# A change to a kernel

A Trainium2 kernel in raw Bass. Each change is traced through the code before it is run; then its result is given, and at the end why.

## The kernel

This version passes the check below. Parts that the changes do not touch are left out, as marked.

~~~python
import concourse.bass as bass
from concourse import mybir
from contextlib import ExitStack
FP32 = mybir.dt.float32
U32 = mybir.dt.uint32
BF16 = mybir.dt.bfloat16
ALU = mybir.AluOpType
ACT = mybir.ActivationFunctionType
AX = mybir.AxisListType
P = 128
D = 128
GRID = 8
PATCHES = GRID * GRID
SEQ = PATCHES + 1
PATCH = 28
IN_D = 3 * PATCH * PATCH
KT = IN_D // P
KR = IN_D - KT * P
H, DH = 8, 64
INNER = H * DH
CH = INNER // P
SCALE = DH ** -0.5
ORDER = 3
E0, E1 = 64, 8
CAPACITY = 128
F0, F1 = 512, 256
EPS = 1e-5
REGION = 66 * 128
BANK = 512
CHUNK_IMAGES = 8
ROW = 2 * D + 4
spent = []
def stage_scope(nc):
    ctx = ExitStack()
    def sb(name, shape, dt=FP32):
        return ctx.enter_context(nc.sbuf_tensor(name, shape, dt))
    def sem(name):
        spent.append(ctx.enter_context(nc.semaphore(name)))
        return spent[-1]
    return ctx, sb, sem
class FirstConstants:
    def __init__(self, ident, alpha_raw, alphas, asum, abv, bv_col, b_q, neg_b_q, mean_w, spread_w, center_w, dist_pair):
        self.ident, self.alpha_raw, self.alphas, self.asum, self.abv = ident, alpha_raw, alphas, asum, abv
        self.bv_col, self.b_q, self.neg_b_q = bv_col, b_q, neg_b_q
        self.mean_w, self.spread_w, self.center_w, self.dist_pair = mean_w, spread_w, center_w, dist_pair
def patch_embed(nc, images, x_main, x_tail, h, xn, ps, w_src, w_tok, b_tok, pos, cls, own_loads, later_loads, consts):
    n = CHUNK_IMAGES * PATCHES
    pairs = images // (2 * CHUNK_IMAGES)
    last_pair = pairs - 1
    half = P // 2
    HK = KT // 2
    TRI = 3
    SETS = HK // TRI
    RING = 9
    RT = 5
    COPIES = 11
    lo, hi = slice(0, half), slice(half, P)
    ctx, sb, sem = stage_scope(nc)
    with ctx:
        xb = sb("x_chunk", [P, RING, 4, n])
        xe = sb("x_ends", [P, 2, n])
        xd = sb("x_ends_gap", [half, 2, n])
        sums = sb("w_sums", [P, 5, HK, half])
        five_seven, three_seven, six, one, two_four, five = (
            sb(f"part_{c}", [P, n]) for c in ("57", "37", "6", "1", "24", "5"))
        tr = xn[:, 0:RT * 3 * n].rearrange("p (r q n) -> p r q n", r=RT, q=3)
        first_in = [sem(f"x_first_{i}") for i in range(2)]
        x_in = [sem(f"x_in_{i}") for i in range(RING)]
        end_in = [sem(f"x_end_in_{i}") for i in range(2)]
        w_in = [sem(f"w_in_{i}") for i in range(2 * SETS)]
        w_end_in, ends_clear, ends_used, gap_done = (sem("w_end_in"), sem("ends_clear"), sem("ends_used"),
                                                     sem("ends_gap"))
# ... lines 73 to 78 stand in the diff
                                                     sem("folded"))
        block = ctx.enter_context(nc.Block())
        def since(eng, sm, value):
            if value > 0:
                eng.wait_ge(sm, value)
        def x_ready(eng, m):
            eng.wait_ge(x_in[m % RING], 32 * (m // RING) + (32 if m % RING else 0))
        def x_at(m, q):
            return xb[:, m % RING, q, :]
        def own_tokens(c):
            return h[:, c * (CHUNK_IMAGES * SEQ):(c + 1) * (CHUNK_IMAGES * SEQ)]\
                .rearrange("p (b t) -> p b t", t=SEQ)[:, :, 1:SEQ]
        @block.sync
        def _(sp):
            def load_w(i):
                ks = slice(i * TRI, (i + 1) * TRI)
                sp.dma_start(w_tok[:, ks, :], w_src[:, ks, :]).then_inc(w_in[i], 16)
            for m in range(pairs * HK):
                p, k = divmod(m, HK)
                if p == 0 and k % TRI == 0:
                    load_w(k // TRI)
                    load_w(SETS + k // TRI)
                since(sp, step_done, m - RING + 1)
                for c in range(2):
                    both = x_main[2 * p + c:2 * p + c + 1].rearrange("o p (g k) n -> (o p) g k n", g=2)
                    sp.dma_start(xb[:, m % RING, c::2, :], both[:, :, k, :])\
                        .then_inc(first_in[c] if m == 0 else x_in[m % RING], 16)
                if k == TRI - 1:
                    if p == 0:
                        for r in range(2):
                            sp.dma_start(w_tok[r * half:(r + 1) * half, KT, :],
                                         w_src[0:half, KT, :]).then_inc(w_end_in, 16)
                        sp.wait_ge(ends_clear, 2)
                    since(sp, ends_used, p - 1)
                    for dst, c in ((xe[0:KR, p % 2, :], 0), (xe[half:half + KR, p % 2, :], 1), (xd[0:KR, p % 2, :], 1)):
                        sp.dma_start(dst, x_tail[2 * p + c:2 * p + c + 1, :, :].rearrange("o p n -> (o p) n"))\
                            .then_inc(end_in[p % 2], 16)
        @block.tensor
        def _(pe):
            def eight_products(p):
                base = 4 * (p % 2)
                for k in range(HK):
                    m = p * HK + k
                    if p == 0 and k % TRI == 0:
                        pe.wait_ge(w_in[k // TRI], 16)
                        pe.wait_ge(w_in[SETS + k // TRI], 16)
                    if m:
                        x_ready(pe, m)
                    for c in range(2):
                        if m == 0:
                            pe.wait_ge(first_in[c], 16)
                        for g in range(2):
                            last = nc.tensor.matmul(ps[:, base + c, :], w_tok[:, g * HK + k, :], x_at(m, 2 * g + c),
                                                    start=(k == 0 and g == 0), stop=False)
                    last.then_inc(step_done, 1)
                if p == 0:
                    pe.wait_ge(w_end_in, 32)
                pe.wait_ge(end_in[p % 2], 48 * (p // 2 + 1))
                for c in range(2):
                    rows = slice(c * half, (c + 1) * half)
                    last = nc.tensor.matmul(ps[:, base + c, :], w_tok[rows, KT, :], xe[rows, p % 2, :],
                                            start=False, stop=True)
                last.then_inc(tok_ps, 1)
            def seven_products(p, k):
                m = p * HK + k
                base = 4 * (p % 2)
                low_first = m % 2 == 0
                x_ready(pe, m)
                def product(bank, side, weights, moving, start=None, stop=None):
                    return nc.tensor.matmul(ps[side, base + bank, :], weights, moving,
                                            start=k == 0 if start is None else start,
                                            stop=k == HK - 1 if stop is None else stop)
                first, second, fourth = (tr[:, m % RT, i] for i in range(3))
                sides = ((0, lo), (1, hi)) if low_first else ((1, hi), (0, lo))
                for i, side in sides:
                    product(0, side, w_tok[:, (HK + k, k)[i], lo], x_at(m, (2, 0)[i]))
                t = m - HK + 1
                if k == 0 and p == 1:
                    pe.wait_ge(sums_done, 5 * SETS)
                pe.wait_ge(t_done[0], t)
                pe.wait_ge(t_done[1], t)
                for i, side in sides:
                    product(2, side, sums[:, i, k, :], (first, second)[i])
                pe.wait_ge(t_done[3], t)
                for i, side in sides:
                    product(1, side, sums[:, 3 + i, k, :], (x_at(m, 3), fourth)[i])
                pe.wait_ge(t_done[2], t)
                product(3, lo if low_first else hi, sums[:, 2, k, :], x_at(m, 1), start=k < 2, stop=k >= HK - 2)\
                    .then_inc(step_done, 1)
            def ends(p):
                base = 4 * (p % 2)
                pe.wait_ge(end_in[p % 2], 48 * (p // 2 + 1))
                pe.wait_ge(gap_done, p)
                for bank, side, rows, moving in ((0, lo, lo, xe), (1, hi, lo, xd), (1, lo, hi, xe), (3, hi, hi, xe)):
                    last = nc.tensor.matmul(ps[side, base + bank, :], w_tok[rows, KT, side], moving[rows, p % 2, :],
# ... lines 174 to 180 stand in the diff
                for k in range(HK):
# ... lines 182 to 189 stand in the diff
                return nc.scalar.activation(dst, src, ACT.Copy)
            def evict(p):
                a, b, c, d = (ps[:, 4 * (p % 2) + i, :] for i in range(4))
# ... lines 193 to 200 stand in the diff
                act.wait_ge(joined, 5 * (p - 1) + 3)
                copy(one[hi], three_seven[hi]).then_inc(u2_copied, 1)
            for dst, src in own_loads:
                act.dma_start(dst, src).then_inc(own_loaded, 16)
            act.wait_ge(own_loaded, 16 * len(own_loads))
            act.wait_ge(step_done, HK)
            for dst, src in later_loads:
                act.dma_start(dst, src).then_inc(later_loaded, 16)
            act.wait_ge(later_loaded, 16 * len(later_loads))
            nc.scalar.activation(consts.alphas[:, :, :], consts.alpha_raw, ACT.Gelu).then_inc(gelu_done, 1)
            act.wait_ge(gelu_done, 1)
# ... lines 212 to 217 stand in the diff
                pool.wait_ge(means_set, 1)
                pool.wait_ge(later_loaded, 16 * len(later_loads))
                nc.gpsimd.tensor_tensor(consts.center_w[:, :], consts.ident[:, :], consts.mean_w[:, :], ALU.subtract)\
                    .then_inc(folded_w, 1)
                nc.gpsimd.tensor_scalar(consts.neg_b_q[:, :], consts.b_q, -1.0, None, ALU.mult).then_inc(folded_w, 1)
                pool.wait_ge(gelu_done, 1)
                nc.gpsimd.tensor_tensor(consts.asum[:, :], consts.alphas[:, :, 0], consts.alphas[:, :, 1], ALU.add)\
                    .then_inc(asum_done, 1)
                pool.wait_ge(asum_done, 1)
                nc.gpsimd.tensor_tensor(consts.asum[:, :], consts.asum[:, :], consts.alphas[:, :, 2], ALU.add)\
                    .then_inc(asum_done, 1)
                pool.wait_ge(asum_done, 2)
                nc.gpsimd.tensor_tensor(consts.abv[:, :], consts.asum[:, :], consts.bv_col, ALU.mult)\
                    .then_inc(folded_w, 1)
            nc.gpsimd.memset(consts.mean_w[:, :], 1.0 / D).then_inc(means_set, 1)
            nc.gpsimd.memset(consts.spread_w[:, :], 1.0 / 32).then_inc(folded_w, 1)
            nc.gpsimd.memset(consts.dist_pair[:, :, :], 0.0).then_inc(folded_w, 1)
            fold_constants()
            pool.wait_ge(folded_w, 5)
        @block.vector
        def _(dve):
            hv = h[:, :].rearrange("p (b t) -> p b t", t=SEQ)
            def weight_sums(j):
                k1, k2 = slice(j * TRI, (j + 1) * TRI), slice(HK + j * TRI, HK + (j + 1) * TRI)
                dve.wait_ge(w_in[j], 16)
                dve.wait_ge(w_in[SETS + j], 16)
                w11, w21, w12, w22 = w_tok[:, k1, lo], w_tok[:, k1, hi], w_tok[:, k2, lo], w_tok[:, k2, hi]
                nc.vector.tensor_tensor(sums[:, 0, k1, :], w21, w22, ALU.add).then_inc(sums_done, 1)
                nc.vector.tensor_tensor(sums[:, 2, k1, :], w11, w21, ALU.subtract).then_inc(sums_done, 1)
                nc.vector.tensor_scalar(sums[:, 4, k1, :], w22, -1.0, None, ALU.mult).then_inc(sums_done, 1)
                dve.wait_ge(sums_done, 5 * j + 1)
                nc.vector.tensor_tensor(sums[:, 1, k1, :], sums[:, 0, k1, :], w11, ALU.subtract).then_inc(sums_done, 1)
                dve.wait_ge(sums_done, 5 * j + 4)
                nc.vector.tensor_tensor(sums[:, 3, k1, :], w12, sums[:, 1, k1, :], ALU.subtract).then_inc(sums_done, 1)
            def fourth_term(m):
                dve.wait_ge(t_done[1], m - HK + 1)
                nc.vector.tensor_tensor(tr[:, m % RT, 2], tr[:, m % RT, 1], x_at(m, 2), ALU.subtract)\
                    .then_inc(t_done[3], 1)
            def terms(m, behind):
                t = m - HK + 1
                x0, x1, x3 = (x_at(m, q) for q in (0, 1, 3))
                x_ready(dve, m)
                dve.wait_ge(step_done, m - RT + 1)
                nc.vector.tensor_tensor(tr[:, m % RT, 0], x1, x0, ALU.subtract).then_inc(t_done[0], 1)
                if behind:
                    fourth_term(m - 1)
                dve.wait_ge(t_done[0], t)
                nc.vector.tensor_tensor(tr[:, m % RT, 1], x3, tr[:, m % RT, 0], ALU.subtract).then_inc(t_done[1], 1)
                nc.vector.tensor_tensor(x1, x3, x1, ALU.subtract).then_inc(t_done[2], 1)
            def ends_gap(p):
                dve.wait_ge(end_in[p % 2], 48 * (p // 2 + 1))
                nc.vector.tensor_tensor(xd[:, p % 2, :], xe[lo, p % 2, :], xd[:, p % 2, :], ALU.subtract)\
                    .then_inc(gap_done, 1)
            def finish(c, src):
                nc.vector.scalar_tensor_tensor(
                    out=own_tokens(c), in0=src.rearrange("p (b t) -> p b t", t=PATCHES), scalar=b_tok[:, 0:1],
# ... lines 274 to 282 stand in the diff
                done = 5 * (p - 1)
                if part == 0:
                    dve.wait_ge(evicted, COPIES * p)
                    add(three_seven[:, :], three_seven[:, :], five_seven[:, :])
                elif part == 1:
                    add(six[:, :], six[:, :], one[:, :])
                elif part == 2:
                    dve.wait_ge(joined, done + 2)
                    add(three_seven[:, :], three_seven[:, :], six[:, :])
                elif part == 3:
                    dve.wait_ge(u2_copied, p)
                    add(one[:, :], one[:, :], two_four[:, :])
                elif part == 4:
                    add(three_seven[hi], three_seven[hi], five[hi])
                elif part == 5:
                    dve.wait_ge(joined, done + 4)
                    finish(2 * p, one[:, :])
                else:
                    dve.wait_ge(joined, done + 5)
                    finish(2 * p + 1, three_seven[:, :])
            nc.vector.memset(xe[:, :, :], 0.0).then_inc(ends_clear, 1)
            nc.vector.memset(xd[:, :, :], 0.0).then_inc(ends_clear, 1)
            for j in range(SETS):
                weight_sums(j)
            dve.wait_ge(sums_done, 5 * SETS)
# ... lines 308 to 314 stand in the diff
                if not skewed:
                    fourth_term(m)
                if p == 1 and k == 2:
                    finish_classic(0)
                if k == 5:
                    ends_gap(p)
                if p > 1 and k >= 7:
# ... lines 322 to 333 stand in the diff
        self.w, self.src, self.logit, self.prob, self.top = w, src, logit, prob, top
        self.rows = self.T * P
        self.groups = tokens // self.rows
        assert self.groups * self.rows == tokens
    def normed_groups(self, k, size):
        return -(-self.rows * (k + 1) // size)
    def at(self, g, size, lag=3):
        return [k for k in range(self.groups) if self.normed_groups(k, size) + lag - 1 == g]
    def logits_ps(self, ps, k):
        return ps[:, 2, 0:self.T * E0].rearrange("p (t e) -> p t e", e=E0)
    def highest(self, k):
        return self.top[:, k, :, 0].unsqueeze(2).to_broadcast([P, self.T, E0])
class Fold:
    def __init__(self, ident, w_v, scale, w_out, w_cls, left, right, wide, finish):
        self.ident, self.w_v, self.scale, self.w_out, self.w_cls = ident, w_v, scale, w_out, w_cls
        self.left, self.right, self.wide, self.finish = left, right, wide, finish
def layer_norm(nc, tag, tokens, h, xn, ps, center_w, mean_w, spread_w, loads=(), fold=None, stale=(), router=None):
    n = 208
    Q = 4
    QP = P // Q
    half = 2 * n
    groups = tokens // (Q * n)
    assert groups * Q * n == tokens
    SX = 4
    ctx, sb, sem = stage_scope(nc)
    with ctx:
        xc = sb(f"centered_{tag}", [P, SX, Q, n])
        sq = sb(f"squared_{tag}", [P, 2, Q, n])
        log_var = sb(f"log_variance_{tag}", [P, 2, n])
        rstd = sb(f"rstd_{tag}", [P, 2, n])
        eps = sb(f"eps_{tag}", [P, 1])
        eps_set = sem(f"eps_set_{tag}")
        center_ps, copied = sem(f"center_ps_{tag}"), sem(f"copied_{tag}_s")
        squared, var_ps = sem(f"squared_{tag}_s"), sem(f"var_ps_{tag}")
        log_done, rstd_done = sem(f"log_done_{tag}"), sem(f"rstd_done_{tag}")
        spread_ps, normed = sem(f"spread_ps_{tag}"), sem(f"normed_{tag}")
        if fold:
            wv_t = sb(f"wvT_{tag}", [P, CH, D])
            wvt_ps, wvt_sb, wide_ps = sem(f"wvT_ps_{tag}"), sem(f"wvT_sb_{tag}"), sem(f"folded_ps_{tag}")
            wcls_ps, wcls_sb = sem(f"w_cls_ps_{tag}"), sem(f"w_cls_sb_{tag}")
        if router:
            router_in = sem(f"router_in_{tag}")
            l_ps, l_copied = sem(f"logits_ps_{tag}"), sem(f"logits_copied_{tag}")
            top_done, below_done = sem(f"top_done_{tag}"), sem(f"below_done_{tag}")
        extra, banks = (3, 2) if router else (0, 3)
        block = ctx.enter_context(nc.Block())
        def since(eng, sm, value):
            if value > 0:
                eng.wait_ge(sm, value)
        if loads:
            loaded = sem(f"weights_in_{tag}")
            @block.sync
            def _(sp):
                if router:
                    sp.dma_start(router.w, router.src).then_inc(router_in, 16)
                for dst, src in loads:
                    sp.dma_start(dst, src).then_inc(loaded, 16)
                for sm in stale:
                    sp.sem_clear(sm)
                if router:
                    sp.wait_ge(router_in, 16)
                sp.wait_ge(loaded, 16 * len(loads))
        @block.tensor
        def _(pe):
            def center(g):
                for q in (2 * g, 2 * g + 1):
                    since(pe, copied, q + 1 - banks)
                    nc.tensor.matmul(ps[:, q % banks, 0:half], center_w[:, :], h[:, q * half:(q + 1) * half],
                                     start=True, stop=True).then_inc(center_ps, 1)
            def variance(g):
                pe.wait_ge(squared, g + 1)
                since(pe, log_done, g)
                for i in range(Q):
                    last = nc.tensor.matmul(ps[i * QP:(i + 1) * QP, 3, 0:n], mean_w[:, 0:QP],
                                            sq[:, g % 2, i, :], start=True, stop=True)
                last.then_inc(var_ps, 1)
            def spread(g):
                pe.wait_ge(rstd_done, g + 1)
                since(pe, normed, g)
                for i in range(Q):
# ... lines 414 to 488 left out
        def _(dve):
            nc.vector.memset(eps[:, :], EPS).then_inc(eps_set, 1)
            def copy(g):
                since(dve, squared, g - SX + 1)
                since(dve, normed, g - SX + 1)
                for q in (2 * g, 2 * g + 1):
                    dve.wait_ge(center_ps, q + 1)
                    nc.vector.tensor_copy(xc[:, g % SX, 2 * (q % 2):2 * (q % 2) + 2, :],
                                          ps[:, q % banks, 0:half].rearrange("p (i n) -> p i n", n=n)).then_inc(copied, 1)
# ... lines 498 to 509 left out
            for g in range(groups + 2 + extra):
                if g < groups:
                    copy(g)
# ... lines 513 to 524 left out
            if fold:
                dve.wait_ge(wide_ps, 1)
                fold.finish(ps[:, 1, 0:fold.wide]).then_inc(wcls_sb, 1)
# ... lines 528 to 540 left out
        self.before, self.all_ones = before, all_ones
# ... lines 542 to 551 left out
        self.j, self.even, self.fixed, self.pairs = j, j % 2 == 0, fixed, pairs
# ... lines 553 to 556 left out
def paced(eng, pairs, depth, step, unroll=4):
# ... lines 558 to 573 left out
def attention(nc, tag, images, h, xn, ps, ident, w_qkv, w_out, w_out_sw, b_out, b_q, b_k, w_cls, alphas,
              w_dist, dist, dist_pair, mean_w, route=None, blocks=None):
    masked = alphas is not None
    pairs, quads = images // 2, images // 4
# ... lines 578 to 583 left out
    ctx, sb, sem = stage_scope(nc)
    with ctx:
# ... lines 586 to 712 left out
        QK_BANK, R_BANK, T_BANK, V_BANK, C_BANK = (((6, 4, 5, 7), (4, 5), 2, 7, 7) if masked else
# ... lines 714 to 1108 left out
        def _(dve):
# ... lines 1110 to 1119 left out
            def probs_out(t):
# ... lines 1121 to 1124 left out
                src = ps[:, T_BANK, :].rearrange("p (c i q) -> p (c i) q", c=CH, i=2)
                out = pt[:, k].rearrange("p c i q -> p (c i) q")
                if masked:
                    upto(dve, tc_sb, t.h - (1 if t.even else 0), quads)
                    nc.vector.tensor_tensor(out[:, :, 1:SEQ], src, out[:, :, 0:1].to_broadcast([P, 2 * CH, PATCHES]),
                                            ALU.subtract).then_inc(t_sb, 1)
                else:
                    nc.vector.tensor_copy(out[:, :, 1:SEQ], src).then_inc(t_sb, 1)
# ... lines 1133 to 1149 left out
            done, loop = [0], [0]
            def number_of(t, n):
                return n if t.fixed else (t.g - LEAD) * PER_LOOP + n
            def chained(ins):
                done[0] += 1
                ins.then_inc(chain, 1)
                return done[0]
# ... lines 1157 to 1235 left out
            def weigh_choices(t):
# ... lines 1237 to 1240 left out
                after(t, done[0])
# ... lines 1242 to 1278 left out
            def find_blocks():
                def settle():
                    dve.wait_ge(chain, done[0])
# ... lines 1282 to 1326 left out
            if route:
# ... lines 1328 to 1334 left out
                dve.wait_ge(chain, done[0])
                chained(nc.vector.tensor_tensor(starts[:, :], starts[:, :], route.expert_ids[:, 1:E1 - 1], ALU.mult))
                dve.wait_ge(consts, 5 + E1 - 1)
            def step(t):
                if route and not t.fixed and t.j == 0:
                    loop[0] = done[0]
                if route and t.fixed and t.g == pairs // unroll and t.j == 0:
                    assert done[0] - loop[0] == PER_LOOP
                    done[0] += PER_LOOP * (pairs // unroll - LEAD - 1)
# ... lines 1344 to 1750 left out
    ctx, sb, sem = stage_scope(nc)
# ... lines 1752 to 1759 left out
        both = sb("both_choices", [P, 2, T + 1, E0], BF16)
# ... lines 1761 to 1945 left out
        self.nc, self.ps, self.ident, self.region = nc, ps, ident, region
# ... lines 1947 to 2018 left out
        nc, ps, blk, hid, xt, RB = self.nc, self.ps, self.blk, self.hid, self.xt, self.RB
# ... lines 2020 to 2055 left out
        nc, ps, hid, xt, wb, RW, WB = self.nc, self.ps, self.hid, self.xt, self.wb, self.RW, self.WB
# ... lines 2057 to 2085 left out
        nc, ps, hid, wb, blk, half_y, ys = self.nc, self.ps, self.hid, self.wb, self.blk, self.half_y, self.ys
# ... lines 2087 to 2132 left out
        ps = ctx.enter_context(nc.psum_tensor("ps", [P, 8, BANK], FP32))
        S = {}
# ... lines 2135 to 2294 left out
~~~

## The check

Each version is built for the chip and then run in the instruction-level simulator with its race detector on. The run must end, and the outputs must be finite and agree with the reference within bounds. A version can fail by a data race, a semaphore race, a deadlock, NaN or inf, wrong values, a read of memory that it has not written, or a refusal by the build. The simulator fills memory that was never written with NaN and refuses most reads of bytes that still belong to an earlier tile. The race detector takes semaphore waits and drains, with what follows from them, as order. Queue order serves between TensorE's matmuls and transposes, except in the row-tile case below; on another engine it does not order a compute instruction's write after an earlier compute instruction's read, whatever the distance. It also counts as data races, when nothing orders them, two engines on one PSUM bank and 32-partition quadrant, reads included; two matmuls from different row tiles of one tiling mode into one bank and quadrant; and two Pool instructions in which different Q7 cores both read or both write the same 16 partitions, the cores being counted from each operand's start partition. A wait on an engine's compute instruction covers its earlier compute instructions. Most reads of SBUF or PSUM bytes last written under another tensor's name are refused, padding included.

## Change 1, to the kernel above

~~~diff
--- before.py
+++ after.py
@@ -73,6 +73,7 @@
         sums_done, step_done, tok_ps = sem("w_sums_done"), sem("step_done"), sem("tok_ps")
         t_done = [sem(f"t{i}_done") for i in range(4)]
         evicted, joined, u2_copied = sem("parts_evicted"), sem("parts_joined"), sem("u2_copied")
+        own_copied = sem("parts_copied_dve")
         tok_done, cls_done = sem("tok_done"), sem("cls_done")
         own_loaded, later_loaded = sem("own_loaded"), sem("later_loaded")
         means_set, gelu_done, asum_done, folded_w = (sem("means_set"), sem("alphas_gelu"), sem("alpha_summed"),
@@ -174,7 +175,7 @@
                                             start=False, stop=False)
                 last.then_inc(ends_used, 1)
             eight_products(0)
-            for p in range(1, last_pair):
+            for p in range(1, pairs):
                 if p == 2:
                     pe.wait_ge(tok_done, 2)
                 since(pe, evicted, COPIES * (p - 2))
@@ -182,8 +183,6 @@
                     seven_products(p, k)
                     if k == 5 + p % 2:
                         ends(p)
-            pe.wait_ge(evicted, COPIES * (last_pair - 2))
-            eight_products(last_pair)
         @block.scalar
         def _(act):
             def copy(dst, src):
@@ -193,8 +192,14 @@
                 act.wait_ge(step_done, HK * (p + 1))
                 act.wait_ge(tok_done, 2 * p)
                 for dst, src in ((three_seven[lo], b[lo]), (three_seven[hi], d[hi]),
-                                 (five_seven[lo], c[lo]), (five_seven[hi], d[lo]),
-                                 (six[lo], c[hi]), (six[hi], c[hi]), (one[lo], a[hi]), (one[hi], a[hi]),
+                                 (five_seven[lo], c[lo]), (five_seven[hi], d[lo])):
+                    copy(dst, src).then_inc(evicted, 1)
+                if p == last_pair:
+                    copy(two_four[lo], a[lo]).then_inc(evicted, 1)
+                    copy(two_four[hi], b[hi]).then_inc(evicted, 1)
+                    copy(five[hi], c[lo]).then_inc(evicted, 1)
+                    return
+                for dst, src in ((six[lo], c[hi]), (six[hi], c[hi]), (one[lo], a[hi]), (one[hi], a[hi]),
                                  (two_four[lo], a[lo]), (two_four[hi], b[hi]), (five[hi], c[lo])):
                     copy(dst, src).then_inc(evicted, 1)
             def copy_u2(p):
@@ -212,6 +217,7 @@
             for p in range(1, last_pair):
                 evict(p)
                 copy_u2(p)
+            evict(last_pair)
         @block.gpsimd
         def _(pool):
             def fold_constants():
@@ -274,9 +280,35 @@
                     in1=pos[:, 1:SEQ].unsqueeze(1).to_broadcast([P, CHUNK_IMAGES, PATCHES]),
                     op0=ALU.add, op1=ALU.mult).then_inc(tok_done, 1)
             def finish_classic(p):
-                dve.wait_ge(tok_ps, 1 + p // last_pair)
+                dve.wait_ge(tok_ps, 1)
                 for c in range(2):
                     finish(2 * p + c, ps[:, 4 * (p % 2) + c, :])
+            def last_join():
+                p = last_pair
+                a, b, c, d = (ps[:, 4 * (p % 2) + i, :] for i in range(4))
+                done = 5 * (p - 1)
+                dve.wait_ge(step_done, HK * (p + 1))
+                dve.wait_ge(tok_done, 2 * p)
+                for dst, src in ((one[lo], a[hi]), (one[hi], a[hi])):
+                    nc.vector.tensor_copy(dst, src).then_inc(own_copied, 1)
+                dve.wait_ge(own_copied, 2)
+                for side in (lo, hi):
+                    nc.vector.tensor_tensor(six[side], one[side], c[hi], ALU.add).then_inc(joined, 1)
+                dve.wait_ge(evicted, COPIES * (p - 1) + 4)
+                nc.vector.tensor_tensor(five_seven[:, :], three_seven[:, :], five_seven[:, :], ALU.add)\
+                    .then_inc(joined, 1)
+                dve.wait_ge(joined, done + 3)
+                nc.vector.tensor_tensor(three_seven[:, :], five_seven[:, :], six[:, :], ALU.add).then_inc(joined, 1)
+                dve.wait_ge(evicted, COPIES * (p - 1) + 6)
+                dve.wait_ge(joined, done + 4)
+                nc.vector.tensor_tensor(one[lo], one[lo], two_four[lo], ALU.add).then_inc(joined, 1)
+                nc.vector.tensor_tensor(one[hi], three_seven[hi], two_four[hi], ALU.add).then_inc(joined, 1)
+                dve.wait_ge(evicted, COPIES * (p - 1) + 7)
+                nc.vector.tensor_tensor(three_seven[hi], three_seven[hi], five[hi], ALU.add).then_inc(joined, 1)
+                dve.wait_ge(joined, done + 6)
+                finish(2 * p, one[:, :])
+                dve.wait_ge(joined, done + 7)
+                finish(2 * p + 1, three_seven[:, :])
             def add(out, a, b):
                 nc.vector.tensor_tensor(out, a, b, ALU.add).then_inc(joined, 1)
             def join(p, part):
@@ -308,7 +340,7 @@
             dve.wait_ge(own_loaded, 16 * len(own_loads))
             nc.vector.tensor_scalar(hv[:, :, 0], pos[:, 0:1].to_broadcast([P, images]), cls[:, 0:1],
                                     None, ALU.mult).then_inc(cls_done, 1)
-            for m in range(HK, last_pair * HK):
+            for m in range(HK, pairs * HK):
                 p, k = divmod(m, HK)
                 skewed = p > 1
                 terms(m, skewed and m > 2 * HK)
@@ -322,12 +354,10 @@
                     join(p - 1, k - 7)
                 if p > 2 and k < 5:
                     join(p - 2, k + 2)
-            fourth_term(last_pair * HK - 1)
+            fourth_term(pairs * HK - 1)
             for part in range(2, 7):
-                join(last_pair - 2, part)
-            for part in range(7):
                 join(last_pair - 1, part)
-            finish_classic(last_pair)
+            last_join()
 class Router:
     T = 5
     def __init__(self, tokens, w, src, logit, prob, top):
~~~

### Trace

1. The diff, in order.
 - New semaphore `own_copied`.
 - PE: the seven-product loop runs to `pairs`; the wait on `evicted` and `eight_products(last_pair)` go.
 - ACT `evict`: four copies first; for `last_pair` three more (`two_four` lo/hi, `five[hi]`), then return.
 - ACT: `evict(last_pair)` is appended, without `copy_u2`.
 - DVE: `finish_classic` waits `tok_ps` >= 1; new `last_join` reads banks a and c and uses `one`, `six`, `five_seven`, `three_seven`, `two_four`, `five`.
 - DVE: the terms loop runs to `pairs * HK`; the tail is `fourth_term`, joins of `last_pair - 1`, then `last_join`.

2. Sizes. IN_D = 2352, so KT = 18, KR = 48, HK = 9, TRI = 3, SETS = 3. The value of `images` is not printed. REGION = 8448 suggests 128 images (8320 tokens, which 832 and 640 both divide), so pairs = 8 and last_pair = 7 are used below. The arithmetic is symbolic in p otherwise.

3. Does PE starve or overwrite in pair 7? `since(pe, evicted, COPIES * (p - 2))` waits for 55, which evicts 1 to 5 supply, and pair 5 was the last user of banks 4 to 7. Steps m = 63..71 need t_done counts up to 71 - 9 + 1 = 63. The DVE loop now gives 63 of t0, t1 and t2, and `fourth_term(71)` gives the 63rd of t3. `ends(7)` follows k = 6 and waits `gap_done` 7; `ends_gap` runs for p = 1..7 at k = 5. `end_in[1]` must reach 48 * 4 = 192, and pairs 1, 3, 5, 7 supply it. These counts close.

4. Does x slot reuse stay ordered? SP writes slot m % 9 after `step_done` m - 8, and that increment follows PE waits on all four t_done semaphores. The DVE readers and the in-place writer of x1 are covered. The tr slot m % 5 is rewritten after `step_done` m - 4, so step m - 5 is done.

5. The removed block. `eight_products(7)` gave the second `tok_ps`; the only waiter shown for it was `finish_classic(last_pair)`, now gone too. `finish_classic(0)` needs 1, which `eight_products(0)` gives. `step_done` still reaches 72.

6. Is there a circular wait between ACT and DVE? In pair 7 the DVE calls join(5, 2..6) at k = 0..4, so `tok_done` reaches 12. Then evict(6) can run (`step_done` 63, `tok_done` 12). At k = 7 join(6, 0) waits `evicted` 66, which evicts 1..6 give. After the loop, join(6, 2) brings `joined` to 28, copy_u2(6) waits exactly 5 * 5 + 3 = 28, and join(6, 3) waits `u2_copied` 6. evict(7) waits `step_done` 72 and `tok_done` 14; both arrive. There is no cycle.

7. PSUM banks in the last pair. ACT reads b[lo], d[hi], c[lo], d[lo], a[lo], b[hi], c[lo]. DVE reads a[hi] twice and c[hi] twice. In bank a the split is ACT on quadrants 0-1, DVE on 2-3; bank c likewise. The PSUM page of the Trainium skill states that different quadrants of one bank may be accessed together. PE has finished by `step_done` 72. No collision.

8. Operand legality. `six[lo] = one[lo] + c[hi]` has one SBUF input at partition 0 and one PSUM input at 64. The VectorE page's different-quadrant hang concerns two SBUF tensor inputs, and only one is in SBUF here; at most one input is PSUM. `one[hi] = three_seven[hi] + two_four[hi]` has both at 64. Legal by these rules.

9. Values and counts in `last_join`. done = 30 and `evicted` base = 66.
 - Copies: `one[lo]` = `one[hi]` = a_hi; `own_copied` 2 is awaited.
 - `six` both sides = a_hi + c_hi, `joined` 31 and 32.
 - `evicted` 70: `five_seven` = `three_seven` + `five_seven`, `joined` 33.
 - Wait 33, then `three_seven` = `five_seven` + `six`, `joined` 34.
 - Waits `evicted` 72 and `joined` 34; `one[lo]` += `two_four[lo]` (35); `one[hi]` = `three_seven[hi]` + `two_four[hi]` (36).
 - Wait `evicted` 73; `three_seven[hi]` += `five[hi]` (37).
 - Waits 36, finish; wait 37, finish.
 The lower sum is a_hi + a_lo and the upper is the U2 value plus b_hi, matching what parts 0 to 4 with `copy_u2` compute. The arithmetic agrees.

10. Are all overwrites ordered? The entry wait on `tok_done` 14 covers the earlier reads of `one`, `six` and `three_seven`. `three_seven` is written at 34 after its reader at 33: `dve.wait_ge(joined, done + 3)` closes it. `one[lo]` and `one[hi]` are written at 35 and 36 after their readers 31 and 32: the wait on 34 closes it.

11. Write 37 against read 36. Instruction 36 reads `three_seven[hi]` as `in0`. Instruction 37 writes `three_seven[hi]`, partitions 64-127, all 512 columns. Between them stands only `dve.wait_ge(evicted, COPIES * (p - 1) + 7)`. Could that imply 36 has completed? `evicted` 73 comes from ACT's `copy(five[hi], c[lo])`, and evict(7) waits only on `step_done` and `tok_done` at its start, never on `joined` above 30. So no chain leads from 36 to it. `dve.wait_ge(joined, done + 6)` comes only after write 37. The check says queue order on VectorE does not order a write after an earlier read, whatever the distance. In the old flow the reader of `three_seven[hi]` was `copy_u2`, and `dve.wait_ge(u2_copied, p)` stood ahead of part 4; the new tail has no counterpart. This is an unordered write after read.

12. Remaining places. The semaphore waits have a single incrementing engine each, so no new count ambiguity appears. `five_seven` written at 33 and read at 34 is covered. Finishes wait on 36 and 37. The new semaphore adds no SBUF bytes.

13. Weighing. Counts, banks and values all agree, and no deadlock is in sight. The one fault is step 11, present on every schedule because no wait separates the pair. The forecast is a data race on `three_seven[hi]` in SBUF between two VectorE adds in `last_join`.

Verdict before the run: it fails with a data race (chance of passing: 5 in 100).

### Result

The version passed the check. It also gave the right result on a Trainium2 chip.

## Why change 1 passed

A near version failed with a data race:

~~~text
PsumBankConflict: PSUM bank conflict (core 0): DVE READ(ps) and the earlier Activation READ(ps) both use PSUM bank 6, partitions 0-31, and nothing orders them: the earlier instruction is Activation instruction #89 and engine DVE is only synchronized with Activation instructions through #86.
Prior Instruction I-1275 : ACT Activation out=[dt.float32@part_57_set:[[512, 64], [1, 512]]] in=[dt.float32@ps_set+3072:[[4096, 64], [1, 512]], 0, 1, 0] func=ActivationFunctionType.Copy  update:S[parts_evicted]++1
Current Instruction I-1929 : DVE TensorCopy out=[dt.float32@part_5_set+32768:[[512, 64], [1, 512]]] in=[dt.float32@ps_set+3072:[[4096, 64], [1, 512]]]  update:S[parts_copied_dve]++1
~~~

From that version to this one:

~~~diff
--- before.py
+++ after.py
@@ -198,4 +198,5 @@
                     copy(two_four[lo], a[lo]).then_inc(evicted, 1)
                     copy(two_four[hi], b[hi]).then_inc(evicted, 1)
+                    copy(five[hi], c[lo]).then_inc(evicted, 1)
                     return
                 for dst, src in ((six[lo], c[hi]), (six[hi], c[hi]), (one[lo], a[hi]), (one[hi], a[hi]),
@@ -294,5 +295,4 @@
                 for side in (lo, hi):
                     nc.vector.tensor_tensor(six[side], one[side], c[hi], ALU.add).then_inc(joined, 1)
-                nc.vector.tensor_copy(five[hi], c[lo]).then_inc(own_copied, 1)
                 dve.wait_ge(evicted, COPIES * (p - 1) + 4)
                 nc.vector.tensor_tensor(five_seven[:, :], three_seven[:, :], five_seven[:, :], ALU.add)\
@@ -301,8 +301,8 @@
                 nc.vector.tensor_tensor(three_seven[:, :], five_seven[:, :], six[:, :], ALU.add).then_inc(joined, 1)
                 dve.wait_ge(evicted, COPIES * (p - 1) + 6)
-                dve.wait_ge(own_copied, 3)
                 dve.wait_ge(joined, done + 4)
                 nc.vector.tensor_tensor(one[lo], one[lo], two_four[lo], ALU.add).then_inc(joined, 1)
                 nc.vector.tensor_tensor(one[hi], three_seven[hi], two_four[hi], ALU.add).then_inc(joined, 1)
+                dve.wait_ge(evicted, COPIES * (p - 1) + 7)
                 nc.vector.tensor_tensor(three_seven[hi], three_seven[hi], five[hi], ALU.add).then_inc(joined, 1)
                 dve.wait_ge(joined, done + 6)
~~~

The riskiest place is PSUM bank c of the last pair, which ACT and DVE now both drain. ACT reads `c[lo]` for `five_seven[lo]` and again in `copy(five[hi], c[lo])`; DVE reads only `c[hi]`. In bank a, ACT takes `a[lo]` and DVE `a[hi]`. So the engines meet only on different quadrants, which the PSUM page allows. PE is finished by `dve.wait_ge(step_done, HK * (p + 1))`.

The near version had DVE run `nc.vector.tensor_copy(five[hi], c[lo])` before any wait on the last pair's `evicted`. The message names that pair: DVE reading bank 6, partitions 0-31, against ACT instruction #89 writing `part_57`, with DVE synchronized only through #86. Moving the copy to ACT puts both `c[lo]` reads on one engine, and `dve.wait_ge(evicted, COPIES * (p - 1) + 7)` orders DVE's use of `five[hi]` after it.

One pair is left: `one[hi] = three_seven[hi] + two_four[hi]`, then the in-place write of `three_seven[hi]`. No printed wait covers the read, yet nothing was reported. The result does not show why the detector accepts it. On the chip, the PSUM page calls the VectorE queue strict FIFO, and both adds walk the same partitions and columns in the same order, which makes harm unlikely; the VectorE page's pipeline flush does not settle it, since that page says it is no data-visibility fence and that an operation that is not held starts earlier. The chip run was right.

The trace in hindsight. Step 11 decided the forecast. It found correctly that `dve.wait_ge(evicted, COPIES * (p - 1) + 7)` carries nothing from the DVE read of `three_seven[hi]`, and took the stated rule on a write after an earlier read as enough for a certain report. The pass contradicts that certainty; step 13's "present on every schedule" falls with it. The printed code has no wait that settles the pair, so what was assumed is how the detector treats a reader followed by an in-place add that itself reads and writes the same bytes. Whether that is what spares the pair was not run separately.

Step 11 could have compared the operands: both adds cover `[hi]` at the same start, and the second trails the first in queue order, so the first add was unlikely to read the second's result on the chip.

Step 7 was right and closed the real bank risk; the near message confirms an odd pair with base 4, as step 2 supposed. The counts in step 9 hold: `joined` 31 to 37, `evicted` 70, 72, 73.

To carry over. When PSUM eviction is split between ACT and DVE, list each engine's bank and 32-partition quadrant reads, and keep every read of a shared quadrant on one engine or behind a wait. Weigh a lone same-engine write after read as a possible report, not a certain one, where the writer is an in-place add that itself reads and writes the same bytes.
